# A change to a kernel

A Trainium2 kernel in raw Bass. Each change is traced through the code before it is run; then its result is given, and at the end why.

## The inputs

From the reference program:

~~~python
kernel_name = 'mk_seq_preln_d4_jaxref_r8_2510c3'
~~~

The reference program's inputs, by name, type and shape:

~~~text
L0_attn_hidden_states: float32 [8, 512, 128]
L0_attn_Wq: float32 [128, 128]
L0_attn_Wk: float32 [128, 128]
L0_attn_Wv: float32 [128, 128]
L0_attn_Wo: float32 [128, 128]
L0_ffn_Wv: float32 [128, 128]
L0_ffn_bv: float32 [128]
L0_ffn_Wg: float32 [8, 128]
L0_ffn_bg: float32 [8]
L0_ffn_Wp: float32 [8, 8, 128]
L0_ffn_alpha: float32 []
L0_ffn_g_r: float32 [8]
L0_ffn_b_r: float32 [8]
L0_ffn_g_c: float32 [8]
L0_ffn_b_c: float32 [8]
L0_ffn_W1: float32 [8, 32, 128]
L0_ffn_b1: float32 [8, 32]
L0_ffn_W2: float32 [8, 128, 32]
L0_ffn_b2: float32 [8, 128]
L1_attn_Wq: float32 [128, 128]
L1_attn_Wk: float32 [128, 128]
L1_attn_Wv: float32 [128, 128]
L1_attn_Wo: float32 [128, 128]
L1_attn_bo: float32 [128]
L1_attn_Wf: float32 [8, 64]
L1_attn_bf: float32 [64]
L1_ffn_router_w: float32 [16, 128]
L1_ffn_gate_up_proj: float32 [16, 128, 256]
L1_ffn_down_proj: float32 [16, 128, 128]
L1_ffn_shared_gate_w: float32 [512, 128]
L1_ffn_shared_up_w: float32 [512, 128]
L1_ffn_shared_down_w: float32 [128, 512]
L2_attn_WQ: float32 [128, 128]
L2_attn_WK: float32 [128, 128]
L2_attn_WV: float32 [128, 128]
L2_ffn_expert_sel: float32 [32, 128]
L2_ffn_keys: float32 [32, 128, 64]
L2_ffn_values: float32 [32, 64, 128]
L3_attn_norm1_w: float32 [128]
L3_attn_norm2_w: float32 [128]
L3_attn_dw_kernel: float32 [128, 1, 4]
L3_attn_dw_bias: float32 [128]
L3_attn_pw_w: float32 [128, 128]
L3_attn_pw_b: float32 [128]
L3_attn_x_proj_w: float32 [104, 8]
L3_attn_dt_proj_w: float32 [8, 8]
L3_attn_dt_proj_b: float32 [8]
L3_attn_A_log: float32 [16, 48]
L3_attn_out_proj_w: float32 [128, 128]
L3_attn_out_proj_b: float32 [128]
L3_attn_gate_w: float32 [256, 128]
L3_attn_up_w: float32 [256, 128]
L3_attn_down_w: float32 [128, 256]
L3_ffn_W_fc: float32 [512, 128]
L3_ffn_W_proj: float32 [128, 512]
~~~

## The kernel

This version passes the check below. Parts that the changes do not touch are left out, as marked.

~~~python
import numpy as np
import concourse.bass as bass
from concourse import mybir
from contextlib import ExitStack
NL = 8
D, T, NT = 128, 512, 4
BIGNEG = -1.7014118346046923e38
class Op:
    def __init__(self, eng, fn, waits, cost):
        self.eng, self.fn, self.waits, self.cost = eng, fn, waits, cost
        self.used, self.n, self.sem, self.end = False, 0, None, None
        self.rank = cost
class Queues:
    NAMES = ("tensor", "vector", "scalar", "gpsimd", "sync")
    AFTER = dict(tensor=158, vector=92, scalar=116, gpsimd=26, sync=60)
    BEFORE = dict(tensor=72, vector=37, scalar=37, gpsimd=63, sync=70)
    def __init__(self):
        self.q = {e: [] for e in self.NAMES}
        self.free = {e: 0.0 for e in self.NAMES}
        self.into = None
    def put(self, eng, fn, *waits, sem=None, cost=100.0):
        flat = []
        for w in waits:
            flat += [w] if isinstance(w, Op) else [x for x in (w or []) if x is not None]
        for w in flat:
            w.used = True
        op = Op(eng, fn, flat, cost)
        op.sem = sem
        if self.into is None:
            self.place(op)
        else:
            self.into[eng].append(op)
        return op
    def start(self, op):
        t = self.free[op.eng]
        for w in op.waits:
            if w.end is None:
                return None
            t = max(t, w.end + self.BEFORE[op.eng])
        return t
    def place(self, op):
        t = self.start(op)
        self.free[op.eng] = t + (50.0 if op.sem is not None else op.cost)
        op.end = t + op.cost + self.AFTER[op.eng]
        self.q[op.eng].append(op)
    def merge(self, programs, ahead=120):
        held = [{e: [] for e in self.NAMES} for _ in programs]
        alive = [True] * len(programs)
        while True:
            for i, g in enumerate(programs):
                while alive[i] and sum(map(len, held[i].values())) < ahead:
                    self.into = held[i]
                    alive[i] = next(g, self) is not self
                    self.into = None
            best = None
            for i, h in enumerate(held):
                for e, ops in h.items():
                    if ops:
                        t = self.start(ops[0])
                        if t is None:
                            continue
                        key = ((t + 15 * i) // 200, ops[0].rank)
                        if best is None or key < best[0]:
                            best = (key, i, e)
            if best is None:
                break
            self.place(held[best[1]][best[2]].pop(0))
        assert not any(ops for h in held for ops in h.values())
    def number(self):
        for ops in self.q.values():
            n = 0
            for op in ops:
                if op.used and op.sem is None:
                    n += 1
                    op.n = n
    def emit(self, eng, name, sems):
        seen = {}
        for op in self.q[name]:
            need = {}
            for w in op.waits:
                key = w.sem if w.sem is not None else sems[w.eng]
                val = 16 if w.sem is not None else w.n
                if need.get(key.num, (None, 0))[1] < val:
                    need[key.num] = (key, val)
            for k, (s, val) in need.items():
                if seen.get(k, 0) < val:
                    eng.wait_ge(s, val)
                    seen[k] = val
            ins = op.fn(eng)
            if op.sem is not None:
                ins.then_inc(op.sem, 16)
            elif op.used:
                ins.then_inc(sems[name], 1)
def program(nc, x_d, w_d, out_d, cols, groups):
    f32, bf16, f32r = mybir.dt.float32, mybir.dt.bfloat16, mybir.dt.float32r
    ALU, ACT, AX = mybir.AluOpType, mybir.ActivationFunctionType, mybir.AxisListType.X
    NB = x_d.shape[1] // T
    W = w_d.shape[1]
    Q = Queues()
    ctx = ExitStack()
    with ctx:
        def sb(name, shape, dt=f32):
            return ctx.enter_context(nc.sbuf_tensor(name, shape, dt))
        def sem(name):
            return ctx.enter_context(nc.semaphore(name))
        base = -(-nc.sbuf_base // 32) * 32
        wt = sb("wt", [128, W])
        gu = cols["f1gu"]
        gu_hi = nc.alloc_sbuf_tensor_at("gu_hi", [128, gu[1] - gu[0]], f32r, offset=base + 4 * gu[0], align_bytes=4)
        gu_lo = sb("gu_lo", [128, gu[1] - gu[0]], f32r)
        sems = {e: sem("s_" + e) for e in Q.q}
        def wv(name):
            a, b = cols[name]
            return wt[:, a:b]
        def width(ap):
            n = 1
            for z in ap.shape[1:]:
                n *= z
            return n
        def pe(fn, *w, cost):
            return Q.put("tensor", fn, *w, cost=cost)
        def dve(fn, *w, n=512):
            return Q.put("vector", fn, *w, cost=62 + 1.05 * n)
        def act(fn, *w, n=512, ptr=0):
            return Q.put("scalar", fn, *w, cost=52 + 0.833 * n + 93 * ptr)
        def pool(fn, *w, cost):
            return Q.put("gpsimd", fn, *w, cost=cost)
        def mm(out, l, r, start, stop, *w, loose=False):
            n = width(r)
            c = max(214, 1.676 * n) if r.dtype == f32 else max(56, 0.421 * n)
            return pe(lambda e: e.matmul(out, l, r, start=start, stop=stop, skip_group_check=loose), *w, cost=c)
        def tr(out, i, *w):
            n = i.shape[0]
            return pe(lambda e: e.transpose(out, i, wv("ident")[0:n, 0:n]), *w, cost=n * 0.86)
        def tt(out, a, b, op, *w):
            return dve(lambda e: e.tensor_tensor(out, a, b, op), *w, n=width(out))
        def ptt(out, a, b, op, *w):
            n = width(out)
            return pool(lambda e: e.tensor_tensor(out, a, b, op), *w, cost=160 * n + 300 if op == POW else 170 + 2.06 * n)
        def ts(out, a, s1, op0, s2, op1, *w):
            n = width(out) // 2 + 58 * sum(not isinstance(z, (int, float, type(None))) for z in (s1, s2))
            if op1 is None:
                return dve(lambda e: e.tensor_scalar(out, a, s1, None, op0), *w, n=n)
            return dve(lambda e: e.tensor_scalar(out, a, s1, s2, op0, op1), *w, n=n)
        def cp(out, a, *w):
            return dve(lambda e: e.tensor_copy(out, a), *w, n=width(out))
        def stt(out, a, s, b, op0, op1, *w):
            return dve(lambda e: e.scalar_tensor_tensor(out, a, s, b, op0, op1), *w, n=width(out))
        def red(out, a, op, *w, neg=None):
            return dve(lambda e: e.tensor_reduce(out, a, AX, op, negate=neg), *w, n=width(a))
        def rcp(out, a, *w):
            return dve(lambda e: e.reciprocal(out, a), *w, n=8 * width(out))
        def ac(out, a, f, *w, **kw):
            ptr = sum(not isinstance(z, (int, float)) for z in kw.values())
            return act(lambda e: e.activation(out, a, f, **kw), *w, n=width(out), ptr=ptr)
        MUL, ADD, SUB, MAX, LT, POW = ALU.mult, ALU.add, ALU.subtract, ALU.max, ALU.is_lt, ALU.pow
        COPY, IDN, EXP, TANH, SQR, RELU, LN, ABS = (ACT.Copy, ACT.Identity, ACT.Exp, ACT.Tanh, ACT.Square,
                                                    ACT.Relu, ACT.Ln, ACT.Abs)
        xt = [sb(f"xt{i}", [128, T]) for i in range(3)]
        s_x = [sem(f"s_x{b}") for b in range(NB)]
        s_w = [sem(f"s_w{g}") for g in range(len(groups))]
        s_o = [sem(f"s_o{b}") for b in range(NB)]
        t_w, t_x = {}, {}
        def load_x(b, *w):
            dst = xt[b % 3]
            return Q.put("sync", lambda e: e.dma_start(dst[:, :], x_d[:, b * T:(b + 1) * T]), *w, sem=s_x[b], cost=2500)
        t_x[0] = load_x(0)
        for g, (a, b) in enumerate(groups):
            t_w[g] = Q.put("sync", lambda e, a=a, b=b: e.dma_start(wt[:, a:b], w_d[:, a:b]), t_w[g - 1] if g else None,
                           sem=s_w[g], cost=2000 + 2.9 * (b - a))
            if g == 0 and NB > 1:
                t_x[1] = load_x(1)
        for i in range(2, min(3, NB)):
            t_x[i] = load_x(i)
        identb = sb("identb", [128, 128], bf16)
        mqb = sb("mqb", [128, 128], bf16)
        half_b1 = sb("half_b1", [128, 2])
        wfs = sb("wfs", [128, 256], f32r)
        gb2 = sb("gb2", [128, 4])
        wdt = sb("wdt", [128, 128])
        sst = sb("sst", [128, 512], f32r)
        negA = sb("negA", [128, 6])
        sel8 = sb("sel8", [128, 256], bf16)
        sel32 = sb("sel32", [128, 2048], bf16)
        repr_ = sb("repr", [128, 1024], f32r)
        C = {}
        def bf3(dst1, dst2, dst3, src, r1, r2, *w):
            d = cp(dst1, src, *w)
            d = tt(r1, src, dst1, SUB, d)
            d = cp(dst2, r1, d)
            d = tt(r2, r1, dst2, SUB, d)
            return cp(dst3, r2, d)
        def select(dst, n, i):
            v = dst.rearrange("p (e f) -> p e f", f=i)
            b = lambda k: wv("ident")[:, k * n:k * n + n].unsqueeze(2).to_broadcast([128, n, i])
            d = tt(v, b(0), b(1), ADD, t_w[0])
            return tt(v, v, b(2), ADD, d)
        def consts(o, layer):
            if layer in C:
                return
            C[layer] = True
            if layer == "attn0":
                C["id"] = cp(identb[:, :], wv("ident"), t_w[0])
                C["mq"] = cp(mqb[:, :], wv("mneg"))
                z = pool(lambda e: e.memset(sst[:, :].bitcast(f32), 0.0), cost=450)
                C["sst"] = cp(sst[:, :].rearrange("p (g k c) -> p g k c", g=4, k=4)[:, :, 0:4:2, :],
                              wv("ident").rearrange("p (g c) -> p g c", g=4).unsqueeze(2).to_broadcast([128, 4, 2, 32]),
                              z, t_w[0])
            if layer == "ffn0":
                C["b1"] = ts(half_b1[:, :], wv("b1"), 0.5, MUL, None, None, t_w[1])
                a0 = ac(gb2[:, 0:1], wv("alpha"), EXP, t_w[1], scale=-1.0)
                a1 = ts(gb2[:, 1:2], gb2[:, 0:1], 1.0, ADD, None, None, a0)
                a2 = rcp(gb2[:, 2:3], gb2[:, 1:2], a1)
                ts(wv("gc"), wv("gc"), gb2[:, 2:3], MUL, None, None, a2)
                C["gb"] = ts(wv("bc"), wv("bc"), gb2[:, 2:3], MUL, None, None, a2)
                C["sel8"] = select(sel8[:, :], 8, 32)
            if layer == "attn1":
                lo, hi, raw = o.T[9][:, 0:256], o.T[9][:, 256:512], wv("a1f")
                d = cp(wfs[:, :], raw, t_w[2])
                d = tt(lo, raw, wfs[:, :].bitcast(f32), SUB, d)
                d = ts(hi, wfs[:, :].bitcast(f32), wv("hl")[:, 0:1], MUL, None, None, d)
                C["wfs"] = stt(wfs[:, :], lo, wv("hl")[:, 1:2], hi, MUL, ADD, d)
            if layer == "later":
                C["sel32"] = select(sel32[:, :], 32, 64)
                for d_ in range(8):
                    C["rep"] = cp(repr_[:, 128 * d_:128 * d_ + 128].rearrange("p (h j) -> p h j", j=8),
                                  wv("ident").rearrange("p (h j) -> p h j", j=8)[:, :, d_:d_ + 1].to_broadcast([128, 16, 8]))
            if layer == "attn3":
                m = mm(o.P[3][:, 0:128], wv("dtx"), wv("dtp"), True, True, t_w[6], o.f[3])
                o.f[3] = C["wdt"] = cp(wdt[:, :], o.P[3][:, 0:128], m)
                c0 = ac(negA[:, :], wv("Alog"), EXP, t_w[6])
                C["A"] = ts(negA[:, :], negA[:, :], -1.0, MUL, None, None, c0)
        def split_gu(o, k):
            if ("gu", k) in C:
                return
            c = slice(512 * k, 512 * k + 512)
            raw, i = wv("f1gu")[:, c], 9 if k % 2 else 19
            a = ac(o.R[i], raw, COPY, t_w[3])
            d = tt(gu_lo[:, c], raw, o.R[i].bitcast(f32), SUB, a)
            C["gu", k] = ac(gu_hi[:, c], o.R[i].bitcast(f32), COPY, d)
        class S:
            pass
        NTILE = 22
        def stream(s):
            o = S()
            o.P = [ctx.enter_context(nc.psum_tensor(f"P{s}{i}", [128, 512], f32)) for i in range(4)]
            base = -(-nc.sbuf_base // 32) * 32
            o.M = sb(f"M{s}", [128, NTILE * T])
            o.MR = nc.alloc_sbuf_tensor_at(f"MR{s}", [128, NTILE * T], f32r, offset=base)
            o.T = [o.M[:, i * T:(i + 1) * T] for i in range(NTILE)]
            o.R = [o.MR[:, i * T:(i + 1) * T] for i in range(NTILE)]
            o.sm = sb(f"sm{s}", [128, 392])
# ... lines 253 to 256 left out
        def tiles(o, a, b):
            return o.M[:, a * T:b * T]
        def bcol(ap):
            return ap.to_broadcast([128, 128])
        def v3(ap, a):
            return ap.rearrange("p (a b) -> p a b", a=a)
        def outs(o, b, h, w, first, last, *wait):
            for j in range(4):
                c = slice(128 * j, 128 * j + 128)
                m = mm(o.P[b][:, c], h[:, c], w, first and j == 0, last, *wait, o.f[b] if first else None, loose=True)
                m.rank = 858
            return m
        def moments(o, rows, m):
            st = o.st
            s = [dve(lambda e, j=j: e.bn_stats(st[:, 6 * j:6 * j + 6], rows[:, 128 * j:128 * j + 128]), m, n=128)
                 for j in range(4)]
            for j in range(4):
                d = dve(lambda e, j=j: e.bn_aggr(st[:, 24 + 2 * j:26 + 2 * j], st[:, 6 * j:6 * j + 6]), s[j], n=8)
            mv = st[:, 24:32].rearrange("p (j c) -> p j c", c=2)
            return d, mv[:, :, 0], mv[:, :, 1]
        def to_features(o, xtok, b, dst, *w, scale=None):
            for j in range(4):
                m = tr(o.P[b][:, 128 * j:128 * j + 128], xtok[:, 128 * j:128 * j + 128], w[j if len(w) == 4 else 0], o.f[b])
            if scale is None:
                o.f[b] = a = ac(dst, o.P[b][:, :], COPY, m)
            else:
                o.f[b] = a = ac(dst, o.P[b][:, :], COPY, m, scale=scale)
            return a
        XT = NTILE - 1
        def norm(o, x, t_in, dst, xk=None):
            xk, st = o.T[XT] if xk is None else xk, o.st
            d, _, var = moments(o, x, t_in)
            d = ts(st[:, 32:36], var, 1e-5, ADD, None, None, d)
            o.rs = p = ptt(st[:, 36:40], st[:, 32:36], wv("mhalf")[:, 0:4], POW, d)
            d = []
            for j in range(4):
                c = slice(128 * j, 128 * j + 128)
                d.append(ts(xk[:, c], x[:, c], st[:, 24 + 2 * j:25 + 2 * j], SUB, st[:, 36 + j:37 + j], MUL, p))
            o.tt = d[3]
            if dst is not None:
                o.t = to_features(o, xk, 1, dst, *d)
            yield
        def rms(o, rows, t_in, dst, gain, of_norm=False):
# ... lines 300 to 308 left out
            d = ts(st[:, 32:36], st[:, 0:4], 1e-6, ADD, None, None, d)
            p = ptt(st[:, 36:40], st[:, 32:36], wv("mhalf")[:, 0:4], POW, d)
            d = []
            for j in range(4):
# ... lines 313 to 316 left out
        def topk_left(o, vals, k, mx, rep, fill, t_in):
            for j in range(4):
                m = dve(lambda e, j=j: e.max(mx[:, j, :], vals[:, j, :]), t_in, n=40)
            m = dve(lambda e: e.memset(mx[:, :, k:8], -3.0e38), m, n=32)
            for j in range(4):
                r = dve(lambda e, j=j: e.match_replace(rep[:, j, :], mx[:, j, :], vals[:, j, :], fill), m, n=40)
            return m, r
# ... lines 324 to 341 left out
        def parts(o, w, xn, b, hi, lo, scale, *wait):
            P, f = o.P, o.f
            m = mm(P[b][:, :], wv(w), xn[:, :], True, True, o.t, f[b], *wait)
            a = ac(hi[:, :], P[b][:, :], COPY, m, scale=scale)
            f[b] = d = stt(lo[:, :], P[b][:, :], scale, hi.bitcast(f32), MUL, SUB, a)
            return d
        def stack(o, hi, lo, g, b, dst, t_hl, *wait):
            P, f = o.P, o.f
            mm(P[b][0:96, :], sst[:, 128 * g:128 * g + 96], hi[:, :], True, False, t_hl, f[b], C["sst"])
            m = mm(P[b][0:96, :], sst[:, 128 * g + 32:128 * g + 128], lo[:, :], False, True)
            f[b] = a = ac(dst[0:96, :], P[b][0:96, :], COPY, m, *wait)
            return a, m
        def attn0(o, x, t_in):
# ... lines 355 to 366 left out
            a = ac(ks[0:96, :], P[1][0:96, :], COPY, m)
            f[1] = tks_ = tt(ks[64:96, :], P[1][64:96, :], ks.bitcast(f32)[64:96, :], SUB, a)
            tqs, tks, used = [None] * 4, [None] * 4, [None] * 4
            def stack_q(g):
                tqs[g], mq[0] = stack(o, kst[1], qst[3], g, 2 + g % 2, qst[g], thl)
            def spread_k(g):
                args = (v3(kst[g % 2][0:96, :], 4),
                        ks.bitcast(f32)[0:96, 128 * g:128 * g + 128].unsqueeze(1).to_broadcast([96, 4, 128]),
                        wv("hms")[0:96, :].unsqueeze(2).to_broadcast([96, 4, 128]), MUL, tks_,
                        used[g - 2] if g > 1 else mq[0] if g else None)
                tks[g] = ptt(*args) if g else tt(*args)
            mq = [None]
            thl = parts(o, "a0q", xn, 2, kst[1], qst[3], float(8.0 ** -0.5))
# ... lines 380 to 386 left out
            def score(n):
                g, w = n // 4, n % 4
                b = n % 2
                used[g] = mm(P[b][:, :], qst[g][0:96, 128 * w:128 * w + 128], kst[g % 2][0:96, :], True, False,
                             tqs[g], tks[g], f[b])
                tm[n] = mm(v3(P[b][:, :], 4), identb[:, :], mq4, False, True, C["id"], C["mq"])
                if w == 3 and g < 2:
                    spread_k(g + 2)
            def weigh(n):
                g, w = n // 4, n % 4
                b = n % 2
                r = red(negm[:, w, 4 * g:4 * g + 4], v3(P[b][:, :], 4), MAX, tm[n], neg=True)
                for h in range(4):
                    f[b] = ac(pq[b][:, 128 * h:128 * h + 128], P[b][:, 128 * h:128 * h + 128], EXP, r,
                              te[n - 2] if n > 1 else None, bias=negm[:, w, 4 * g + h:4 * g + h + 1])
            def values(n):
                g, w = n // 4, n % 4
                for h in range(4):
                    hh = 4 * (g % 2) + h
                    c = 648 * (g // 2) + 72 * hh
                    pv[n] = mm(P[3][0:72, 128 * w:128 * w + 128], vam[:, c:c + 72], PT[n % 2][:, 128 * h:128 * h + 128],
                               hh == 0 and w == 0, hh == 7, tp[n], tv, f[3], loose=True)
# ... lines 409 to 446 left out
        def silu_times(g, other, th, s, dst, t_g, t_oth, *fr):
            a = ac(th, g, TANH, t_g, *fr, scale=0.5)
            d = stt(s, th, 1.0, g, ADD, MUL, a)
            return d, stt(dst, s, 0.5, other, MUL, MUL, d, t_oth)
        def gates_to_rows(o, g, n, gp, r1, r2, b, dst, z, t_in):
            gv = gp.rearrange("p (j c) -> p j c", j=4)
            d = bf3(gv[:, :, 0:n], gv[:, :, n:2 * n], gv[:, :, 2 * n:3 * n], g, r1, r2, z, t_in)
            for j in range(4):
                m = mm(o.P[b][:, 128 * j:128 * j + 128], gv[:, j, :], identb[:, :], True, True, d, o.f[b])
            o.f[b] = a = ac(dst, o.P[b][:, :], COPY, m)
            return a
        def bfw(tile, i=0):
            return tile[:, 256 * i:256 * i + 256].bitcast(bf16)
        def ffn0(o, x, t_in):
# ... lines 461 to 471 left out
            def hidden(c):
                m = mm(P[3][:, :], wv("f0w1")[:, 128 * c:128 * c + 128], VT[:, :], True, True, f[3], tv)
                a0 = ac(hb[:, :], P[3][:, :], IDN, m, ts1[0], bias=wv("b1")[:, c:c + 1])
                f[3] = ta[c] = ac(th[:, :], P[3][:, :], TANH, a0, C["b1"], scale=0.5, bias=half_b1[:, c:c + 1])
            def swish(c):
                ts1[c] = stt(s1[c][:, :], th[:, :], 1.0, hb[:, :], ADD, MUL, ta[c])
# ... lines 478 to 484 left out
            d = ts(sm[:, 72:104], sm[:, 72:104], 0.125, MUL, None, None, d)
            p = ptt(sm[:, 40:72], sm[:, 72:104], wv("phalf"), POW, d)
            for c in range(2):
                hidden(c)
# ... lines 489 to 494 left out
            d = ts(mean, mean, 0.125, MUL, None, None, d)
            d = tt(g8(cen), rcg, b8(mean), SUB, d)
            d = tt(sq2, cen, cen, MUL, d)
            d = red(var, g8(sq2), ADD, d)
            d = ts(var, var, 0.125, MUL, 1e-5, ADD, d)
            p = ptt(sm[:, 248:256], var, wv("mhalf"), POW, d)
            yield
            d = tt(g8(cen), g8(cen), b8(sm[:, 248:256]), MUL, p, d)
# ... lines 503 to 513 left out
            b48 = lambda z: z.to_broadcast([128, 4, 8])
            d = tt(es, sv, b48(mx[:, :, 0:1]), SUB, r, m_)
            a = ac(sm[:, 352:384], sm[:, 352:384], EXP, d)
            yield
# ... lines 518 to 542 left out
        def attn1(o, x, t_in):
# ... lines 544 to 549 left out
            R_ = o.R[10:17]
# ... lines 551 to 553 left out
            yield from norm(o, x, t_in, xn[:, :])
            tbo = ptt(v3(x, 4), v3(x, 4), wv("a1bo").unsqueeze(1).to_broadcast([128, 4, 128]), ADD, o.tt, t_w[2])
            turn = 0
            def bank():
                nonlocal turn
                turn ^= 1
                return turn
            tks, tkf = [None] * 4, [None] * 8
            mk, done, tqs = [None] * 4, [None] * 8, [None] * 4
            def features(u):
                g, i = u // 2, u % 2
                b = bank()
                for j in range(2):
                    m = mm(P[b][:, 256 * j:256 * j + 256], kst[g % 2][0:98, 256 * i + 128 * j:256 * i + 128 * j + 128],
                           wfs[0:98, :], True, True, tks[g], to, f[b], C["wfs"])
                mk[g] = m
                f[b] = tkf[u] = ac(kf[i][:, :], P[b][:, :], RELU, m, done[u - 2] if u > 1 else None)
# ... lines 571 to 605 left out
            def qfeat(c):
                b, g = bank(), c // 2
                mq[g] = m = mm(P[b][:, :], wfs[0:98, 128 * (c % 2):128 * (c % 2) + 128], qst[g % 2][0:98, :], True, True,
                               tqs[g], to, f[b])
                f[b] = ta[c] = ac(qf[c % 2][:, :], P[b][:, :], RELU, m, used[c % 2])
# ... lines 611 to 626 left out
        def ffn1(o, x, t_in):
# ... lines 628 to 644 left out
            for j in range(4):
                c = xk[:, 128 * j:128 * j + 128]
                d = ts(c, c, sm[:, 172 + j:173 + j], MUL, None, None, d, o.t)
            d2 = ts(mp.rearrange("p (j c) -> p j c", j=4)[:, :, 0:16], rep, -2.0e38, LT, None, None, r, z)
            txs = tmT = None
            def routed():
                nonlocal txs, tmT
                a = to_features(o, xk, 1, xh[:, :], d)
                f[1] = txs = tt(xl[:, :], P[1][:, :], xh.bitcast(f32), SUB, a)
                for j in range(4):
                    m = mm(P[1][:, 128 * j:128 * j + 128], mp[:, 128 * j:128 * j + 128], identb[:, :], True, True, d2, f[1])
                f[1] = tmT = ac(mT, P[1][:, :], COPY, m)
            yield
            um = [None, None]
            tready = [None, None]
            def expert(b, c):
                mm(P[b][:, :], gu_hi[:, c:c + 128], xl[:, :], True, False, f[b], txs, C["gu", c // 512])
                mm(P[b][:, :], gu_lo[:, c:c + 128], xh[:, :], False, False)
                return mm(P[b][:, :], gu_hi[:, c:c + 128], xh[:, :], False, True)
            def up(u):
                i = u % 2
                if u < 4:
                    mg = mm(P[2][:, :], wv("f1sg")[:, 128 * u:128 * u + 128], xn[:, :], True, True, f[2])
                    mu = mm(P[3][:, :], wv("f1su")[:, 128 * u:128 * u + 128], xn[:, :], True, True, f[3])
                    f[2], f[3] = silu_times(P[2][:, :], P[3][:, :], th[i][:, :], s1[i][:, :], tm[i][:, :], mg, mu, um[i])
                    tready[i] = f[3]
                else:
                    e = u - 4
                    mg, mu = expert(2, 256 * e), expert(3, 256 * e + 128)
                    mk = mm(P[1][:, :], bcol(identb[:, e:e + 1]), mT, True, True, tmT, f[1])
                    f[2], f[3] = silu_times(P[2][:, :], P[3][:, :], th[i][:, :], s1[i][:, :], t1[i][:, :], mg, mu, um[i])
                    f[1] = tready[i] = tt(tm[i][:, :], t1[i][:, :], P[1][:, :], MUL, f[3], mk, um[i])
            up(0)
            yield
            for u in range(20):
                i = u % 2
                if u < 19:
                    up(u + 1)
                if u == 0:
                    routed()
                yield
                w = wv("f1sd")[:, 128 * u:128 * u + 128] if u < 4 else wv("f1d")[:, 128 * (u - 4):128 * (u - 4) + 128]
                um[i] = m = outs(o, 0, tm[i], w, u == 0, u == 19, tready[i])
                yield
            f[0] = o.t = tt(x, x, P[0][:, :], ADD, m)
            yield
        def attn2(o, x, t_in):
            P, f, Tt, sm = o.P, o.f, o.T, o.sm
            xn, qT, kT, Vs = Tt[0], Tt[1], Tt[2], Tt[3]
            s_ = tiles(o, 4, 6)[:, 0:768].rearrange("p (i k) -> p i k", i=4)
            vw = tiles(o, 6, 8).rearrange("p (i d) -> p i d", i=8)
            pT = tiles(o, 8, 10).rearrange("p (i d) -> p i d", i=8)
            sc = float(128.0 ** -0.5)
            yield from norm(o, x, t_in, xn[:, :])
            tx = o.t
            m = mm(P[0][:, :], wv("a2q"), xn[:, :], True, True, tx, f[0], t_w[4])
            f[0] = tq = ac(qT[:, :], P[0][:, :], COPY, m, scale=sc)
            m = mm(P[1][:, :], wv("a2k"), xn[:, :], True, True, f[1])
            f[1] = tk = ac(kT[:, :], P[1][:, :], COPY, m)
            ds_ = red(sm[:, 8:9], xn[:, :], ADD, tx)
            yield
            m = mm(P[2][:, 0:128], bcol(sm[:, 8:9]), wv("a2v"), True, True, ds_, f[2])
            f[2] = tvs = ac(Vs[:, 0:128], P[2][:, 0:128], COPY, m)
            k0 = [0, 96, 224, 320]
            for i in range(4):
                m = mm(P[3][:, 128 * i:128 * i + 128], xn[:, k0[i]:k0[i] + 128], wv("a2v"), True, True, f[3])
            f[3] = ac(vw[:, 0:4, :], v3(P[3][:, :], 4), COPY, m)
            yield
            for i in range(4):
                b = i // 2
                c = 192 * (i % 2)
                m = mm(P[b][:, c:c + 192], qT[:, 128 * i:128 * i + 128], kT[:, k0[i]:k0[i] + 192], True, True, tq, tk, f[b])
                if i % 2:
                    f[b] = d = tt(s_[:, i - 1:i + 1, :], v3(P[b][:, 0:384], 2),
                                  wv("bandm")[:, 96 * (i - 1):96 * (i - 1) + 384].rearrange("p (i k) -> p i k", i=2), MUL, m)
            for i in range(4):
                m = mm(P[2][0:64, 128 * i:128 * i + 128], xn[:, k0[i] + 128:k0[i] + 192], wv("a2v"), True, True, f[2])
            f[2] = tvw = ac(vw[0:64, 4:8, :], v3(P[2][0:64, :], 4), COPY, m)
            yield
            d = red(sm[:, 12:16], s_, MAX, d, neg=True)
            a = ac(sm[:, 16:20], sm[:, 12:16], EXP, d)
            for i in range(4):
                a = ac(s_[:, i, :], s_[:, i, :], EXP, d, bias=sm[:, 12 + i:13 + i], accum_out=sm[:, 20 + i:21 + i])
            d = stt(sm[:, 24:28], sm[:, 16:20], 320.0, sm[:, 20:24], MUL, ADD, a)
            d = rcp(sm[:, 28:32], sm[:, 24:28], d)
            dd = tt(sm[:, 32:36], sm[:, 16:20], sm[:, 28:32], MUL, d)
            dn = [ts(s_[:, i, :], s_[:, i, :], sm[:, 16 + i:17 + i], SUB, sm[:, 28 + i:29 + i], MUL, d) for i in range(4)]
            for i in range(4):
                c = x[:, 128 * i:128 * i + 128]
                dd = stt(c, Vs[:, 0:128], sm[:, 32 + i:33 + i], c, MUL, ADD, dd, tvs)
            yield
            for i in range(4):
                m = tr(P[0][:, 128 * i:128 * i + 128], s_[:, i, 0:128], dn[i], f[0])
            f[0] = ac(pT[:, 0:4, :], v3(P[0][:, :], 4), COPY, m)
            for i in range(4):
                m = tr(P[1][0:64, 128 * i:128 * i + 128], s_[:, i, 128:192], f[1])
            f[1] = tp = ac(pT[0:64, 4:8, :], v3(P[1][0:64, :], 4), COPY, m)
            yield
            for i in range(4):
                c = P[2][:, 128 * i:128 * i + 128]
                mm(c, pT[:, i, :], vw[:, i, :], True, False, tp, tvw, f[2])
                m = mm(c, pT[0:64, 4 + i, :], vw[0:64, 4 + i, :], False, True)
            f[2] = o.t = tt(x, x, P[2][:, :], ADD, m, dd)
            yield
        def ffn2(o, x, t_in):
            P, f, Tt, sm = o.P, o.f, o.T, o.sm
            xn = Tt[0]
            rl, hg = Tt[1:5], [Tt[6], Tt[7]]
            z = pool(lambda e: e.memset(bfw(Tt[5], 0).bitcast(f32), 0.0), t_in, cost=300)
            yield from norm(o, x, t_in, xn[:, :])
            tx = o.t
            for j in range(4):
                m = mm(P[1][:, 32 * j:32 * j + 32], xn[:, 128 * j:128 * j + 128], wv("f2s"), True, True, tx, f[1], t_w[5])
            ga, tmp = sm[:, 8:136], sm[:, 136:264]
            f[1] = a = ac(tmp, P[1][:, 0:128], EXP, m, scale=-1.0)
            d = ts(tmp, tmp, 1.0, ADD, None, None, a)
            d = rcp(ga, tmp, d)
            gv = ga.rearrange("p (j e) -> p j e", j=4)
            mx = sm[:, 264:296].rearrange("p (j e) -> p j e", j=4)
            rep = sm[:, 136:264].rearrange("p (j e) -> p j e", j=4)
            _, r = topk_left(o, gv, 4, mx, rep, 0.0, d)
            d = tt(ga, ga, sm[:, 136:264], SUB, r, d)
            gT = bfw(Tt[5], 1)
            r4 = lambda k: Tt[8][:, 128 * k:128 * k + 128].rearrange("p (j e) -> p j e", j=4)
            um = [None, None]
            trl, th = [None] * 4, [None] * 16
            def key(c):
                m = mm(P[2][:, :], wv("f2k")[:, 128 * c:128 * c + 128], xn[:, :], True, True, f[2], tx)
                f[2] = trl[c % 4] = ac(rl[c % 4][:, :], P[2][:, :], RELU, m, th[c - 4] if c > 3 else None)
            def gate(c):
                b = (1, 3)[c % 2]
                m = mm(P[b][:, :], sel32[:, 128 * c:128 * c + 128], gT, True, True, tgT, f[b], C["sel32"])
                f[b] = th[c] = tt(hg[c % 2][:, :], rl[c % 4][:, :], P[b][:, :], MUL, m, trl[c % 4], um[c % 2])
            for c in range(3):
                key(c)
            yield
            tgT = gates_to_rows(o, gv, 32, bfw(Tt[5], 0), r4(0), r4(1), 1, gT, z, d)
            gate(0)
            yield
            for c in range(16):
                if c < 13:
                    key(c + 3)
                if c < 15:
                    gate(c + 1)
                yield
                um[c % 2] = m = outs(o, 0, hg[c % 2], wv("f2v")[:, 128 * c:128 * c + 128], c == 0, c == 15, th[c])
                yield
            f[0] = o.t = tt(x, x, P[0][:, :], ADD, m)
            yield
        def attn3(o, x, t_in):
            P, f, Tt, sm = o.P, o.f, o.T, o.sm
            xk, xh = Tt[0], Tt[1]
            dt, du = Tt[2], Tt[3]
            r_ = lambda z: z.bitcast(f32r)
            dr = o.R[18:22]
            Bc = [Tt[4], Tt[5], Tt[6], Tt[7], Tt[16], Tt[17]]
            dub, aa, bb, xg = [Tt[8], Tt[9]], [Tt[10], Tt[11]], [Tt[12], Tt[13], Tt[14]], Tt[15]
            up = tiles(o, 8, 10)
            i2 = pool(lambda e: e.memset(up[:, 0:3], 0.0), t_in, cost=100)
            yield from norm(o, x, t_in, None, xk)
            yield from rms(o, xk, o.tt, up[:, 3:3 + T], wv("n1w"), of_norm=True)
            txk = ptt(v3(xk[:, :], 4), v3(xk[:, :], 4), wv("a3ob").unsqueeze(1).to_broadcast([128, 4, 128]), ADD, o.t, t_w[6])
            uc = Tt[10][:, :]
            d = ts(uc, up[:, 0:T], wv("dw")[:, 0:1], MUL, wv("dwb"), ADD, o.t, i2, t_w[6])
            for k in range(1, 4):
                d = stt(uc, up[:, k:k + T], wv("dw")[:, k:k + 1], uc, MUL, ADD, d)
            m = mm(P[0][:, :], wv("pwT"), uc, True, True, d, f[0], t_w[6])
            f[0] = th_ = ac(xh[:, :], P[0][:, :], IDN, m, bias=wv("pwb"))
            yield
            m = mm(P[2][:, :], wdt[:, :], xh[:, :], True, True, th_, f[2], C["wdt"])
            f[2] = tb = ac(Tt[11][:, :], P[2][:, :], IDN, m, bias=wv("dtb"))
            def chunk_b(c):
                b = (0, 3)[c % 2]
                m = mm(P[b][:, :], wv("WB")[:, 128 * c:128 * c + 128], xh[:, :], True, True, th_, f[b])
                f[b] = d = cp(Bc[c][:, :], P[b][:, :], m) if c < 4 else ac(Bc[c][:, :], P[b][:, :], COPY, m)
                return d
            chunk_b(0)
            a = ac(Tt[12][:, :], Tt[11][:, :], ABS, tb)
            az = ac(Tt[12][:, :], Tt[12][:, :], EXP, a, scale=-1.0)
            chunk_b(1)
            chunk_b(2)
            dw = ts(Tt[13][:, :], Tt[12][:, :], 1.0, ADD, None, None, az)
            act(lambda e: e.preload_act_table_set("natural_log_exp_and_others"), n=1500)
            al = ac(Tt[14][:, :], Tt[13][:, :], LN, dw)
            ae = ac(Tt[15][:, :], Tt[14][:, :], EXP, al, scale=-1.0)
            tB = [chunk_b(c) for c in (3, 4, 5)]
            d = stt(Tt[12][:, :], Tt[13][:, :], -1.0, Tt[12][:, :], ADD, SUB, dw, az)
            d = tt(Tt[12][:, :], Tt[12][:, :], Tt[15][:, :], MUL, d, ae)
            d = tt(Tt[14][:, :], Tt[14][:, :], Tt[12][:, :], SUB, d)
            tdt = stt(dt[:, :], Tt[11][:, :], 0.0, Tt[14][:, :], MAX, ADD, d)
            d = cp(dr[0], dt[:, :], tdt)
            tdu = tt(du[:, :], dt[:, :], xh[:, :], MUL, tdt, th_)
            d1 = tt(dr[1], dt[:, :], dr[0].bitcast(f32), SUB, d)
            d = cp(dr[2], du[:, :], tdu)
            d2 = tt(dr[3], du[:, :], dr[2].bitcast(f32), SUB, d)
            yield
            NR = 3
            sc, hm_, xm = [None] * 2, [None] * NR, [None]
            dtr = [Tt[2], Tt[3]]
            udt, udu = [None, None], [None, None]
            tdtr, tdub, txg = [None] * 8, [None] * 8, [None] * 8
            def rep(d_, j):
                R = repr_[:, 128 * d_:128 * d_ + 128]
                mm(P[0][:, :], R, dr[j], True, False, d2 if j else d1, f[0], C["rep"])
                return mm(P[0][:, :], R, dr[j + 1], False, True)
            def rep_dt(d_, m):
                f[0] = tdtr[d_] = ac(dtr[d_ % 2][:, :], P[0][:, :], COPY, m, udt[d_ % 2])
            def rep_du(d_, m):
                f[0] = tdub[d_] = ac(dub[d_ % 2][:, :], P[0][:, :], COPY, m, udu[d_ % 2])
            def out_y(d_):
                xm[0] = mm(P[3][:, :], wv("sumd")[:, 8 - d_:136 - d_], xg[:, :], d_ == 0, d_ == 7, txg[d_], f[3])
                return xm[0]
            def gather(n, ts_):
                d_, c = n // 6, n % 6
                i = d_ % 2
                g = 1 + i
                hm_[n % NR] = m = mm(P[g][:, :], wv("WC")[:, 128 * c:128 * c + 128], bb[n % NR][:, :], c == 0, c == 5, ts_, f[g])
                if c == 5:
                    f[g] = m
            def times_x(d_, m):
                f[1 + d_ % 2] = txg[d_] = tt(xg[:, :], xh[:, :], P[1 + d_ % 2][:, :], MUL, m, xm[0])
            rep_dt(0, rep(0, 0))
            rep_du(0, rep(0, 2))
            yield
            ts_ = None
            for n in range(48):
                d_, c = n // 6, n % 6
                i, k = d_ % 2, n % NR
                ta = ac(aa[n % 2][:, :], dtr[i][:, :], EXP, tdtr[d_], sc[n % 2], C["A"], scale=negA[:, c:c + 1])
                if c == 5:
                    tb_ = tt(bb[k][:, :], dub[i][:, :], Bc[c][:, :], MUL, tdub[d_], tB, hm_[k])
                    udt[i], udu[i] = ta, [tb_, tbp]
                else:
                    tbp = tb_ = ptt(bb[k][:, :], dub[i][:, :], Bc[c][:, :], MUL, tdub[d_], tB, hm_[k])
                if d_ < 7:
                    if c == 2:
                        rep_dt(d_ + 1, mr)
                    if c == 4:
                        rep_du(d_ + 1, mr)
                if n:
                    gather(n - 1, ts_)
                if d_ < 7:
                    if c == 1:
                        mr = rep(d_ + 1, 0)
                    if c == 3:
                        mr = rep(d_ + 1, 2)
                if c == 5 and d_:
                    out_y(d_ - 1)
                sc[n % 2] = ts_ = dve(lambda e, k=k, q=n % 2: e.tensor_tensor_scan(
                    bb[k][:, :], aa[q][:, :], bb[k][:, :], 0.0, MUL, ADD), ta, tb_)
                if c == 1 and d_:
                    times_x(d_ - 1, f[1 + (d_ - 1) % 2])
                yield
            gather(47, ts_)
            times_x(7, f[2])
            m = out_y(7)
            y = Tt[2]
            f[3] = a = ac(y[:, :], P[3][:, :], COPY, m)
            m = outs(o, 1, y, wv("a3o"), True, True, a)
            x1, h2 = Tt[3], Tt[4]
            f[1] = tx1 = tt(x1[:, :], xk[:, :], P[1][:, :], ADD, m, txk)
            yield
            yield from rms(o, x1, tx1, h2[:, :], wv("n2w"))
            th2 = o.t
            for c in range(2):
                mg = mm(P[2][:, :], wv("a3g")[:, 128 * c:128 * c + 128], h2[:, :], True, True, th2, f[2])
                mu = mm(P[3][:, :], wv("a3u")[:, 128 * c:128 * c + 128], h2[:, :], True, True, f[3])
                t1 = Tt[5 + c]
                f[2], f[3] = silu_times(P[2][:, :], P[3][:, :], Tt[7 + c][:, :], Tt[9][:, :], t1[:, :], mg, mu)
                m = outs(o, 0, t1, wv("a3d")[:, 128 * c:128 * c + 128], c == 0, c == 1, f[3])
                yield
            d = ptt(x, x, x1[:, :], ADD, t_in, tx1)
            f[0] = o.t = tt(x, x, P[0][:, :], ADD, m, d)
            yield
        def ffn3(o, x, t_in):
            P, f, Tt = o.P, o.f, o.T
            xn, r, n0, n1, tmp, accu = Tt[0], [Tt[1], Tt[2]], Tt[3], [Tt[4], Tt[5]], Tt[6], Tt[7]
            yield from norm(o, x, t_in, xn[:, :])
            tx = o.t
            um = [None, None]
            tr_ = [None, None]
            def up(c):
                i = c % 2
                b = 2 + i
                m = mm(P[b][:, :], wv("f3c")[:, 128 * c:128 * c + 128], xn[:, :], True, True, tx, f[b], t_w[7])
                f[b] = a = ac(r[i][:, :], P[b][:, :], RELU, m, um[i])
                tr_[i] = ac(r[i][:, :], r[i][:, :], SQR, a)
            up(0)
            for c in range(4):
                if c < 3:
                    up(c + 1)
                i = c % 2
                um[i] = m = outs(o, 0, r[i], wv("f3p")[:, 128 * c:128 * c + 128], c == 0, c == 3, tr_[i])
                yield
            f[0] = a = ac(n0[:, :], P[0][:, :], COPY, m, scale=-1.0)
            d_acc = ts(accu[:, :], n0[:, :], -1.0, LT, None, None, a)
            cur, d = n0, a
            yield
            for k in range(4):
                nx = n1[k % 2]
                d1 = stt(tmp[:, :], cur[:, :], 0.9, n0[:, :], MUL, ADD, d, d_acc)
                d = stt(nx[:, :], cur[:, :], -1.0, tmp[:, :], LT, ADD, d1)
                d_acc = stt(accu[:, :], nx[:, :], -1.0, accu[:, :], LT, ADD, d, d_acc)
                cur = nx
                yield
            o.t = stt(x, accu[:, :], 0.2, x, MUL, ADD, d_acc)
            yield
        LAYERS = [attn0, ffn0, attn1, ffn1, attn2, ffn2, attn3, ffn3][:NL]
        t_out = []
        def run(s, o):
            for b in todo:
                x = xt[b % 3][:, :]
                t = [t_x[b], o.t, t_w[0]]
                for layer in LAYERS:
                    consts(o, layer.__name__)
                    yield from layer(o, x, t)
                    t = o.t
                tout = Q.put("sync", lambda e, x=x, b=b: e.dma_start(out_d[:, b * T:(b + 1) * T], x), t, sem=s_o[b],
                             cost=2500)
                t_out.append(tout)
                if b + 3 < NB:
                    t_x[b + 3] = load_x(b + 3, tout)
                yield
        todo = iter(range(NB))
        streams = [stream(s) for s in range(2)]
        Q.merge([run(s, streams[s]) for s in range(2)])
        Q.put("sync", lambda e: e.nop(), *t_out)
        Q.number()
        block = ctx.enter_context(nc.Block())
        @block.sync
        def _(e):
            Q.emit(e, "sync", sems)
        @block.tensor
        def _(e):
            Q.emit(e, "tensor", sems)
        @block.vector
        def _(e):
            Q.emit(e, "vector", sems)
        @block.scalar
        def _(e):
            Q.emit(e, "scalar", sems)
        @block.gpsimd
        def _(e):
            Q.emit(e, "gpsimd", sems)
def layout(I):
    f = np.float32
    cols, parts, groups, at = {}, [], [], 0
    def add(name, a):
        nonlocal at
        a = np.asarray(a, f)
        full = np.zeros((128, a.shape[1]), f)
        full[:a.shape[0]] = a
        cols[name] = (at, at + a.shape[1])
        parts.append(full)
        at += a.shape[1]
    def group():
        groups.append((groups[-1][1] if groups else 0, at))
    def lhs(w):
        return np.ascontiguousarray(np.asarray(w).T)
    def rows(v):
        return np.broadcast_to(np.asarray(v).reshape(1, -1), (128, np.asarray(v).size))
    def col(v, n=1):
        return np.tile(np.asarray(v).reshape(-1), n).reshape(-1, 1)
    def bd(blk):
        blk = np.asarray(blk)
        n = blk.shape[1]
        z = np.zeros((128, 16 * n), f)
        for h in range(16):
            z[8 * h:8 * h + 8, n * h:n * h + n] = blk
        return z
    def chunks(w):
        w = np.asarray(w)
        c = w.shape[0] // 128
        return w.reshape(c, 128, w.shape[1]).transpose(1, 0, 2).reshape(128, -1)
    def thrice(w):
        return np.concatenate([w[:, 32 * (i // 3):32 * (i // 3) + 32] for i in range(12)], 1)
    p = np.arange(128)
    eye = np.eye(128, dtype=f)
    add("ident", eye)
    tri = np.where(p[None, :] > p[:, None], f(BIGNEG), f(0))
    add("mneg", tri)
    add("hms", (p[:, None] % 32 // 8 == np.arange(4)[None]).astype(f))
    add("mhalf", np.full((128, 8), -0.5, f))
    add("phalf", np.full((128, 32), 0.5, f))
    add("a0k", thrice(lhs(I["L0_attn_Wk"])))
    for n, k in (("a0q", "Wq"), ("a0v", "Wv"), ("a0o", "Wo")):
        add(n, lhs(I["L0_attn_" + k]))
    group()
    add("f0v", lhs(I["L0_ffn_Wv"]))
    add("f0bv", col(I["L0_ffn_bv"]))
    add("f0rp", np.concatenate([lhs(I["L0_ffn_Wg"]), lhs(np.asarray(I["L0_ffn_Wp"]).reshape(64, 128))], 1))
    add("f0bg", rows(I["L0_ffn_bg"]))
    add("gr", rows(I["L0_ffn_g_r"]))
    add("br", rows(I["L0_ffn_b_r"]))
    add("gc", rows(I["L0_ffn_g_c"]))
    add("bc", rows(I["L0_ffn_b_c"]))
    add("alpha", rows(I["L0_ffn_alpha"]))
    add("f0w1", lhs(np.asarray(I["L0_ffn_W1"]).reshape(256, 128)))
    add("b1", np.asarray(I["L0_ffn_b1"]).reshape(2, 128).T)
    add("f0w2", chunks(np.asarray(I["L0_ffn_W2"]).transpose(0, 2, 1).reshape(256, 128)))
    b2 = np.zeros((128, 256), f)
    for e in range(8):
        b2[32 * (e % 4), 128 * (e // 4):128 * (e // 4) + 128] = np.asarray(I["L0_ffn_b2"])[e]
    add("f0b2", b2)
    group()
    for n, k in (("a1q", "Wq"), ("a1k", "Wk"), ("a1v", "Wv"), ("a1o", "Wo")):
        add(n, np.asarray(I["L1_attn_" + k]))
    add("a1bo", rows(I["L1_attn_bo"]))
    wf = np.zeros((98, 256), f)
    for r in range(12):
        h = r % 4
        wf[8 * r:8 * r + 8, 64 * h:64 * h + 64] = np.asarray(I["L1_attn_Wf"])
    wf[96:98] = np.tile(np.asarray(I["L1_attn_bf"]), 4)
    add("a1f", wf)
    hl = np.zeros((128, 2), f)
    hl[0:64, 0] = hl[96, 0] = hl[64:96, 1] = hl[97, 1] = 1
    add("hl", hl)
    km = np.zeros((128, 4, 72), f)
    for c in range(4):
        km[0:64, c, 18 * c:18 * c + 9] = 1
        km[64:128, c, 18 * c + 9:18 * c + 18] = 1
    add("kvmask", km.reshape(128, -1))
    group()
# ... lines 1068 to 1112 left out
def kernel(**inputs):
# ... lines 1114 to 1116 left out
    B = x.shape[0]
    xT = np.ascontiguousarray(x.reshape(B * 4, 128, D).transpose(1, 0, 2)).reshape(128, B * T)
    cols, w, groups = layout(inputs)
    nc = _bacc.Bacc("TRN2", target_bir_lowering=False, num_devices=1)
    f32 = mybir.dt.float32
    x_d = nc.dram_tensor("in_x", xT.shape, f32, kind="ExternalInput").ap()
    w_d = nc.dram_tensor("in_w", w.shape, f32, kind="ExternalInput").ap()
    out_d = nc.dram_tensor("out_0", xT.shape, f32, kind="ExternalOutput").ap()
# ... lines 1125 to 1129 left out
~~~

## The check

Each version is built for the chip and then run in the instruction-level simulator with its race detector on. The run must end, and the outputs must be finite and agree with the reference within bounds. A version can fail by a data race, a semaphore race, a deadlock, NaN or inf, wrong values, a read of memory that it has not written, or a refusal by the build. The simulator fills memory that was never written with NaN and refuses most reads of bytes that still belong to an earlier tile.

## Change 1, to the kernel above

~~~diff
--- before.py
+++ after.py
@@ -59,7 +59,7 @@
                         t = self.start(ops[0])
                         if t is None:
                             continue
-                        key = ((t + 15 * i) // 200, ops[0].rank)
+                        key = ((t + 20 * i) // 100, ops[0].rank)
                         if best is None or key < best[0]:
                             best = (key, i, e)
             if best is None:
@@ -834,7 +834,7 @@
             tdt = stt(dt[:, :], Tt[11][:, :], 0.0, Tt[14][:, :], MAX, ADD, d)
             d = cp(dr[0], dt[:, :], tdt)
             tdu = tt(du[:, :], dt[:, :], xh[:, :], MUL, tdt, th_)
-            d1 = tt(dr[1], dt[:, :], dr[0].bitcast(f32), SUB, d)
+            d1 = ptt(dr[1], dt[:, :], dr[0].bitcast(f32), SUB, d)
             d = cp(dr[2], du[:, :], tdu)
             d2 = tt(dr[3], du[:, :], dr[2].bitcast(f32), SUB, d)
             yield
@@ -874,6 +874,8 @@
                 if c == 5:
                     tb_ = tt(bb[k][:, :], dub[i][:, :], Bc[c][:, :], MUL, tdub[d_], tB, hm_[k])
                     udt[i], udu[i] = ta, [tb_, tbp]
+                elif n == 0:
+                    tb_ = tt(bb[k][:, :], dub[i][:, :], Bc[c][:, :], MUL, tdub[d_], tB)
                 else:
                     tbp = tb_ = ptt(bb[k][:, :], dub[i][:, :], Bc[c][:, :], MUL, tdub[d_], tB, hm_[k])
                 if d_ < 7:
~~~

### Trace

1. The diff, hunk by hunk.
 - `merge`: the key becomes `(t + 20 * i) // 100`. Only the interleaving of the two streams on each engine changes.
 - `attn3`: `d1` moves from `tt` (vector) to `ptt` (gpsimd). It writes `dr[1]` = `o.R[19]` and reads `dt` = `Tt[2]` and `dr[0]` = `o.R[18]`.
 - `attn3` loop: for n = 0, `tb_` is a vector `tt` without `hm_[k]`. It writes `bb[0]` = `Tt[12]` and reads `dub[0]` = `Tt[8]` and `Bc[0]` = `Tt[4]`.

2. Can the new key deadlock? `start` returns None until every waited op has an `end`. The earliest created unplaced op is at the head of its list, and its waits were created earlier, so they are already placed. `number` and `emit` run after placement, so the counts follow the new order. No cycle forms. The key does, however, decide which waits of one stream happen to cover the other.

3. n = 0 on vector. `hm_[0]` is None on the first trip, so dropping it loses no wait. `tB` and `tdub[0]` remain. Old readers of `Tt[12]` are the vector ops before `tdt`. `tdub[0]` follows `rep(0, 2)`, which waits `d2`, a later vector count. The scan at n = 0 waits `tb_`, so its semaphore edge is explicit.

4. Is `tbp` defined at n = 5? Trips n = 1..4 take the `ptt` branch, so `tbp` is n = 4. `udu[0] = [tb_, tbp]` covers pool trips 1..4 by count. The vector op of n = 0 precedes `tb_` of n = 5 and increments, since the scan uses it. At n = 3, `hm_[0]` comes from `gather(0)`, issued at n = 1. At n = 47, c = 5 takes the first branch. This hunk is sound.

5. Is `d1` legal on gpsimd? All three operands are SBUF tiles of 128 partitions by 512 columns, so the Trainium skill's ban on PSUM for GPSIMD is not touched. An f32r output from `ptt` also occurs in `spread_k`: `kst[1]` is `hi` in `parts` and is read through `.bitcast(f32)`. The operand form closes.

6. Readers of `dr[1]`: `rep(d_, 0)` waits `d2 if j else d1`, thus `d1`. Its first matmul reads `dr[0]`, and `d1` waits `d`, the copy that wrote it. For j = 2 the wait is `d2`, after the copy into `dr[2]`. Every read-after-write edge survives.

7. What did the old vector count of `d1` also carry? The vector order was `cp(dr[0])`, `tdu`, `d1`, `cp(dr[2])`, `d2`. `tdu = tt(du, dt, xh, MUL, tdt, th_)` reads `Tt[2]`, and a copy uses it, so it increments. A wait for the old `d1` count therefore implied that `tdu` had finished. The new `d1` waits only `cp(dr[0])`, which lies before `tdu`.

8. Who overwrites `Tt[2]`? `dtr = [Tt[2], Tt[3]]`, and `rep_dt(0, rep(0, 0))` runs `ac(dtr[0], P[0], COPY, m, udt[0])` with `udt[0]` None. Its wait is `m`, which follows `d1` (pool), `f[0]` (scalar, chunk 4) and `C["rep"]` (an old vector count). None of these reaches `tdu`. The wait on `d2` belongs to `rep(0, 2)`, queued after `rep(0, 0)` on tensor. The write-after-read edge from `tdu` to `rep_dt(0)` has gone.

9. Does anything else order it? By cost, `tdu` takes about 600 ns after the copy, while `d1` takes 170 + 2.06 * 512 = 1225 ns and two matmuls follow, so the bytes are normally safe in time. Waits of the other stream can also cover it: a tensor `outs` waiting on a vector `th[c]`, or a scalar `EXP` waiting on a scan, placed after `tdu` and before the copy. That depends on the phase of the streams, which the new key also alters. For `Tt[3]`, `rep_dt(1)` comes after `rep(0, 2)` and so after `d2`; that one is ordered.

10. Weighing. Hunks one and three hold by themselves. The second loses the only printed direct order between the vector read of `dt` and the scalar write to the same tile, in every block. Borrowed waits could hide it in some or all blocks, so the failure is likely rather than certain. The forecast is a data race on `Tt[2]`; values would probably still be correct.

Verdict before the run: it fails with a data race (chance of passing: 42 in 100).

### Result

The version failed with a data race.

~~~text
RaceCondition: Single-core race (core 0)
WRITE(M1) without proper synchronization with prior op READ(M1) which is DVE instruction #870, but this WRITE is only synchronized with DVE instructions through #868.
Prior Instruction I-10695 : DVE TensorTensor out=[dt.float32@M1_set+1536:[[11264, 128], [1, 512]]] in=[dt.float32@M1_set+1024:[[11264, 128], [1, 512]], dt.float32@M1_set+512:[[11264, 128], [1, 512]]] op=AluOpType.mult  update:S[s_vector]++1
Current Instruction I-17165 : ACT Activation wait:S[s_tensor]>=683 out=[dt.float32@M1_set+1024:[[11264, 128], [1, 512]]] in=[dt.float32@P10_set:[[512, 128], [1, 512]], 0, 1, 0] func=ActivationFunctionType.Copy  update:S[s_scalar]++1
~~~

## Trying a fix

Step 8 names this fault, in stream 1: I-10695, DVE #870, is `tdu`, reading `dt` at M1+1024; I-17165 is `rep_dt(0)` copying P10 over it. Its tensor wait, 683, reaches DVE only through #868. That write must wait for `tdu`; seeding `udt[0]` keeps `d1` on gpsimd.

~~~diff
--- before.py
+++ after.py
@@ -842,5 +842,5 @@
             sc, hm_, xm = [None] * 2, [None] * NR, [None]
             dtr = [Tt[2], Tt[3]]
-            udt, udu = [None, None], [None, None]
+            udt, udu = [tdu, None], [None, None]
             tdtr, tdub, txg = [None] * 8, [None] * 8, [None] * 8
             def rep(d_, j):
~~~

`rep_dt(0)` already passes `udt[0]`, so it now waits for the vector read of `Tt[2]`; `tdu` is created earlier and already counted, so neither a deadlock nor a new increment follows. `rep_dt(1)` stays ordered through `d2`, and `udt[0]` becomes `ta` at n = 5. The remaining risk is another borrowed order lost under the new merge key, perhaps in a left-out part. That risk is moderate, and a pass is more likely. Chance of passing: 80 in 100.

The patched version passed the check.

The run confirms the missing edge: with `tdu` in `udt[0]` the check passes; the patched version was not run on a chip. It cures the fault, since `rep_dt(0)`, the reported write, now waits for `tdu`; no other op uses that seed. All three hunks stay; only the freedom of that scalar copy, and of the scalar work queued behind it, to start before `tdu` ends is given up. Making `d1` wait for `tdu` would also order it, but would hold back gpsimd. No run tested a hunk alone.

## Why change 1 failed

The deciding rule is that a write by another engine needs waits that reach every earlier reader of the bytes, on whichever engine it runs. It comes from the message and from the Trainium skill's architecture page, which calls unsynced concurrent access a real hazard. Before the change, the place of `d1` behind `tdu` on vector supplied that order.

Nothing on a chip would hold the write back if `tdu` ran late, and it can be delayed: `tdu` and `d1` each take two SBUF inputs, and the skill's SBUF page lets the loser of the shared port block.

The trace in hindsight. Steps 7 and 8 decided it, and they hold.

Step 3 is false where it says "Old readers of `Tt[12]` are the vector ops before `tdt`": the scalar `az` EXP reads `Tt[12]` in place as well. `dw` waits for `az`, so the finding holds.

Step 9's "normally safe in time" left out the port contention between `tdu` and `d1`; its costs, about 600 and 1225, recount correctly. Its borrowed waits were a guess about the merged schedule. The result settles that doubt: at least one ACT write on stream 1 was uncovered.

Step 8's remark on `C["rep"]` rests on the call of `consts` for "later", which is left out. Step 1's "Only the interleaving of the two streams on each engine changes" is too strong: both streams draw blocks from `todo` and share `C`, so the key can also change which stream takes a block or builds a constant. The patched version showed no second fault behind the first.

To carry over. When an instruction moves from one queue to another, list the neighbours on the old queue that its semaphore count used to cover, and check that each later overwriter of their inputs, and each later reader or writer of their outputs, is still ordered after them, directly or through other waits.
